# Cross-attention phases: order of ACT's transposed-activation step against the exponentials, and Pool's bias pre-adds spread over more groups

A Trainium2 kernel in raw Bass, reviewed for correctness before it was run.

## The reference

~~~python
import numpy as np
import jax
import jax.numpy as jnp
def _softmax(x, axis=-1):
    return jax.nn.softmax(x, axis=axis)
def _gelu(x):
    return jax.nn.gelu(x, approximate=True)
def _silu(x):
    return jax.nn.silu(x)
def _sigmoid(x):
    return jax.nn.sigmoid(x)
def _layernorm(x, axis=-1, eps=1e-05):
    m = jnp.mean(x, axis=axis, keepdims=True)
    v = jnp.var(x, axis=axis, keepdims=True)
    return (x - m) / jnp.sqrt(v + eps)
def _scatter_add(tgt, idx, src, axis=0):
    return tgt.at[idx].add(src)
def _segment_sum(src, seg, n):
    return jax.ops.segment_sum(src, seg, n)
kernel_name = 'mk_xattn_seq_d2_seqx_r2_5af85a'
def setup_inputs(seed: int=0):
    np.random.seed(seed)
    _w = jnp.asarray
    def _rec_inputs():
        import jax
        import jax.numpy as jnp
        _rk = jax.random.key(seed)
        x = -0.0002928 + 1 * jax.random.normal(jax.random.fold_in(_rk, 1), (16, 256, 512), jnp.float32)
        _lenS = 256 - jax.random.randint(jax.random.fold_in(_rk, 7), (16,), 0, max(1, 256 // 4) + 1, jnp.int32)
        _lenS2 = 256 - jax.random.randint(jax.random.fold_in(_rk, 8), (16,), 0, max(1, 256 // 4) + 1, jnp.int32)
        _ctx_1024P = jax.random.normal(jax.random.fold_in(_rk, 11), (16, 16, 512), jnp.float32)
        _ctx_1024c = jax.random.dirichlet(jax.random.fold_in(_rk, 511), 0.3 * jnp.ones((16,), jnp.float32), (16, 256))
        _ctx_1024t = jnp.einsum('bsk,bkd->bsd', _ctx_1024c, _ctx_1024P)
        _ctx_1024t = _ctx_1024t * jax.lax.rsqrt(jnp.mean(jnp.square(_ctx_1024t)) + 1e-12) * 0.953939
        ctx_1024 = -0.00232552 + 0.998121 * (_ctx_1024t + 0.3 * jax.random.normal(jax.random.fold_in(_rk, 611), (16, 256, 512), jnp.float32))
        return (x, ctx_1024)
    x, ctx_1024 = _rec_inputs()
    def _L0_xattn_setup():
        import jax, jax.numpy as jnp
        import numpy as np
        B, N, M, D, H = (2, 1024, 77, 512, 16)
        DH = D // H
        SCALE = DH ** (-0.5)
        EPS = 1e-05
        def _round_ste(x):
            return x + jax.lax.stop_gradient(jnp.round(x) - x)
        def _fq(x, delta, zp, n_bits):
            xi = _round_ste(x / delta) + zp
            xq = jnp.clip(xi, 0.0, 2.0 ** n_bits - 1.0)
            return (xq - zp) * delta
        def _ln(x, g, b):
            mu = jnp.mean(x, -1, keepdims=True)
            var = jnp.var(x, -1, keepdims=True)
            return (x - mu) * jax.lax.rsqrt(var + EPS) * g + b
        def _attn(x, ctx, wq, wk, wv, wo, bo, dq, dk, dv, dw):
            b, n, _ = x.shape
            m = ctx.shape[1]
            q = (x @ wq).reshape(b, n, H, DH).transpose(0, 2, 1, 3)
            k = (ctx @ wk).reshape(b, m, H, DH).transpose(0, 2, 1, 3)
            v = (ctx @ wv).reshape(b, m, H, DH).transpose(0, 2, 1, 3)
            sim = jnp.einsum('bhid,bhjd->bhij', _fq(q, dq, 128.0, 8), _fq(k, dk, 128.0, 8)) * SCALE
            attn = jax.nn.softmax(sim, axis=-1)
            out = jnp.einsum('bhij,bhjd->bhid', _fq(attn, dw, 0.0, 8), _fq(v, dv, 128.0, 8))
            out = out.transpose(0, 2, 1, 3).reshape(b, n, D)
            return out @ wo + bo
        key = jax.random.key(seed)
        ks = jax.random.split(key, 16)
        w = lambda k, s: jax.random.normal(k, s, jnp.float32) * 0.02
        d = lambda v: jnp.full((1,), v, jnp.float32)
        return {'x': jax.random.normal(ks[0], (B, N, D), jnp.float32), 'context': jax.random.normal(ks[1], (B, M, D), jnp.float32), 'ln1_g': jnp.ones((D,), jnp.float32), 'ln1_b': jnp.zeros((D,), jnp.float32), 'ln2_g': jnp.ones((D,), jnp.float32), 'ln2_b': jnp.zeros((D,), jnp.float32), 'ln3_g': jnp.ones((D,), jnp.float32), 'ln3_b': jnp.zeros((D,), jnp.float32), 'a1_wq': w(ks[2], (D, D)), 'a1_wk': w(ks[3], (D, D)), 'a1_wv': w(ks[4], (D, D)), 'a1_wo': w(ks[5], (D, D)), 'a1_bo': jnp.zeros((D,), jnp.float32), 'a2_wq': w(ks[6], (D, D)), 'a2_wk': w(ks[7], (D, D)), 'a2_wv': w(ks[8], (D, D)), 'a2_wo': w(ks[9], (D, D)), 'a2_bo': jnp.zeros((D,), jnp.float32), 'ff_w1': w(ks[10], (D, 8 * D)), 'ff_b1': jnp.zeros((8 * D,), jnp.float32), 'ff_w2': w(ks[11], (4 * D, D)), 'ff_b2': jnp.zeros((D,), jnp.float32), 'd_q1': d(0.02), 'd_k1': d(0.02), 'd_v1': d(0.02), 'd_w1': d(1.0 / 255.0), 'd_q2': d(0.02), 'd_k2': d(0.02), 'd_v2': d(0.02), 'd_w2': d(1.0 / 255.0)}
    _L0_xattn_all = _L0_xattn_setup()
    _L0_xattn_in = {k: v for k, v in _L0_xattn_all.items() if k in ('ln1_g', 'ln1_b', 'ln2_g', 'ln2_b', 'ln3_g', 'ln3_b', 'a1_wq', 'a1_wk', 'a1_wv', 'a1_wo', 'a1_bo', 'a2_wq', 'a2_wk', 'a2_wv', 'a2_wo', 'a2_bo', 'ff_w1', 'ff_b1', 'ff_w2', 'ff_b2', 'd_q1', 'd_k1', 'd_v1', 'd_w1', 'd_q2', 'd_k2', 'd_v2', 'd_w2')}
    del _L0_xattn_all
    def _L1_xattn_setup():
        import jax, jax.numpy as jnp
        import numpy as np
        NUM_HEADS = 8
        QK_CH = 512
        V_CH = 512
        Q_DIM = 512
        KV_DIM = 512
        EPS = 1e-05
        def layernorm(x, w, b):
            mu = jnp.mean(x, axis=-1, keepdims=True)
            var = jnp.mean(jnp.square(x - mu), axis=-1, keepdims=True)
            return (x - mu) * jax.lax.rsqrt(var + EPS) * w + b
        key = jax.random.key(seed)
        ks = jax.random.split(key, 8)
        B, Q, K = (8, 256, 2048)
        s = 0.02
        return {'hidden_states': jax.random.normal(ks[0], (B, Q, Q_DIM), jnp.float32), 'inputs': jax.random.normal(ks[1], (B, K, KV_DIM), jnp.float32), 'ln1_w': jnp.ones((Q_DIM,), jnp.float32), 'ln1_b': jnp.zeros((Q_DIM,), jnp.float32), 'ln2_w': jnp.ones((KV_DIM,), jnp.float32), 'ln2_b': jnp.zeros((KV_DIM,), jnp.float32), 'Wq': jax.random.normal(ks[2], (QK_CH, Q_DIM), jnp.float32) * s, 'bq': jnp.zeros((QK_CH,), jnp.float32), 'Wk': jax.random.normal(ks[3], (QK_CH, KV_DIM), jnp.float32) * s, 'bk': jnp.zeros((QK_CH,), jnp.float32), 'Wv': jax.random.normal(ks[4], (V_CH, KV_DIM), jnp.float32) * s, 'bv': jnp.zeros((V_CH,), jnp.float32)}
    _L1_xattn_all = _L1_xattn_setup()
    _L1_xattn_in = {k: v for k, v in _L1_xattn_all.items() if k in ('ln1_w', 'ln1_b', 'ln2_w', 'ln2_b', 'Wq', 'bq', 'Wk', 'bk', 'Wv', 'bv')}
    del _L1_xattn_all
    return {'x': x, 'ctx_1024': ctx_1024, 'L0_xattn_ln1_g': _L0_xattn_in['ln1_g'], 'L0_xattn_ln1_b': _L0_xattn_in['ln1_b'], 'L0_xattn_ln2_g': _L0_xattn_in['ln2_g'], 'L0_xattn_ln2_b': _L0_xattn_in['ln2_b'], 'L0_xattn_ln3_g': _L0_xattn_in['ln3_g'], 'L0_xattn_ln3_b': _L0_xattn_in['ln3_b'], 'L0_xattn_a1_wq': _L0_xattn_in['a1_wq'], 'L0_xattn_a1_wk': _L0_xattn_in['a1_wk'], 'L0_xattn_a1_wv': _L0_xattn_in['a1_wv'], 'L0_xattn_a1_wo': _L0_xattn_in['a1_wo'], 'L0_xattn_a1_bo': _L0_xattn_in['a1_bo'], 'L0_xattn_a2_wq': _L0_xattn_in['a2_wq'], 'L0_xattn_a2_wk': _L0_xattn_in['a2_wk'], 'L0_xattn_a2_wv': _L0_xattn_in['a2_wv'], 'L0_xattn_a2_wo': _L0_xattn_in['a2_wo'], 'L0_xattn_a2_bo': _L0_xattn_in['a2_bo'], 'L0_xattn_ff_w1': _L0_xattn_in['ff_w1'], 'L0_xattn_ff_b1': _L0_xattn_in['ff_b1'], 'L0_xattn_ff_w2': _L0_xattn_in['ff_w2'], 'L0_xattn_ff_b2': _L0_xattn_in['ff_b2'], 'L0_xattn_d_q1': _L0_xattn_in['d_q1'], 'L0_xattn_d_k1': _L0_xattn_in['d_k1'], 'L0_xattn_d_v1': _L0_xattn_in['d_v1'], 'L0_xattn_d_w1': _L0_xattn_in['d_w1'], 'L0_xattn_d_q2': _L0_xattn_in['d_q2'], 'L0_xattn_d_k2': _L0_xattn_in['d_k2'], 'L0_xattn_d_v2': _L0_xattn_in['d_v2'], 'L0_xattn_d_w2': _L0_xattn_in['d_w2'], 'L1_xattn_ln1_w': _L1_xattn_in['ln1_w'], 'L1_xattn_ln1_b': _L1_xattn_in['ln1_b'], 'L1_xattn_ln2_w': _L1_xattn_in['ln2_w'], 'L1_xattn_ln2_b': _L1_xattn_in['ln2_b'], 'L1_xattn_Wq': _L1_xattn_in['Wq'], 'L1_xattn_bq': _L1_xattn_in['bq'], 'L1_xattn_Wk': _L1_xattn_in['Wk'], 'L1_xattn_bk': _L1_xattn_in['bk'], 'L1_xattn_Wv': _L1_xattn_in['Wv'], 'L1_xattn_bv': _L1_xattn_in['bv']}
def reference(x, ctx_1024, L0_xattn_ln1_g, L0_xattn_ln1_b, L0_xattn_ln2_g, L0_xattn_ln2_b, L0_xattn_ln3_g, L0_xattn_ln3_b, L0_xattn_a1_wq, L0_xattn_a1_wk, L0_xattn_a1_wv, L0_xattn_a1_wo, L0_xattn_a1_bo, L0_xattn_a2_wq, L0_xattn_a2_wk, L0_xattn_a2_wv, L0_xattn_a2_wo, L0_xattn_a2_bo, L0_xattn_ff_w1, L0_xattn_ff_b1, L0_xattn_ff_w2, L0_xattn_ff_b2, L0_xattn_d_q1, L0_xattn_d_k1, L0_xattn_d_v1, L0_xattn_d_w1, L0_xattn_d_q2, L0_xattn_d_k2, L0_xattn_d_v2, L0_xattn_d_w2, L1_xattn_ln1_w, L1_xattn_ln1_b, L1_xattn_ln2_w, L1_xattn_ln2_b, L1_xattn_Wq, L1_xattn_bq, L1_xattn_Wk, L1_xattn_bk, L1_xattn_Wv, L1_xattn_bv):
    import jax
    import jax.numpy as jnp
    def _L0_xattn_ref(x, context, ln1_g, ln1_b, ln2_g, ln2_b, ln3_g, ln3_b, a1_wq, a1_wk, a1_wv, a1_wo, a1_bo, a2_wq, a2_wk, a2_wv, a2_wo, a2_bo, ff_w1, ff_b1, ff_w2, ff_b2, d_q1, d_k1, d_v1, d_w1, d_q2, d_k2, d_v2, d_w2):
        import jax, jax.numpy as jnp
        import numpy as np
        B, N, M, D, H = (2, 1024, 77, 512, 16)
        DH = D // H
        SCALE = DH ** (-0.5)
        EPS = 1e-05
        def _round_ste(x):
            return x + jax.lax.stop_gradient(jnp.round(x) - x)
        def _fq(x, delta, zp, n_bits):
            xi = _round_ste(x / delta) + zp
            xq = jnp.clip(xi, 0.0, 2.0 ** n_bits - 1.0)
            return (xq - zp) * delta
        def _ln(x, g, b):
            mu = jnp.mean(x, -1, keepdims=True)
            var = jnp.var(x, -1, keepdims=True)
            return (x - mu) * jax.lax.rsqrt(var + EPS) * g + b
        def _attn(x, ctx, wq, wk, wv, wo, bo, dq, dk, dv, dw):
            b, n, _ = x.shape
            m = ctx.shape[1]
            q = (x @ wq).reshape(b, n, H, DH).transpose(0, 2, 1, 3)
            k = (ctx @ wk).reshape(b, m, H, DH).transpose(0, 2, 1, 3)
            v = (ctx @ wv).reshape(b, m, H, DH).transpose(0, 2, 1, 3)
            sim = jnp.einsum('bhid,bhjd->bhij', _fq(q, dq, 128.0, 8), _fq(k, dk, 128.0, 8)) * SCALE
            attn = jax.nn.softmax(sim, axis=-1)
            out = jnp.einsum('bhij,bhjd->bhid', _fq(attn, dw, 0.0, 8), _fq(v, dv, 128.0, 8))
            out = out.transpose(0, 2, 1, 3).reshape(b, n, D)
            return out @ wo + bo
        h1 = _ln(x, ln1_g, ln1_b)
        x = _attn(h1, h1, a1_wq, a1_wk, a1_wv, a1_wo, a1_bo, d_q1, d_k1, d_v1, d_w1) + x
        h2 = _ln(x, ln2_g, ln2_b)
        x = _attn(h2, context, a2_wq, a2_wk, a2_wv, a2_wo, a2_bo, d_q2, d_k2, d_v2, d_w2) + x
        h3 = _ln(x, ln3_g, ln3_b)
        hg = h3 @ ff_w1 + ff_b1
        a, g = jnp.split(hg, 2, axis=-1)
        x = a * jax.nn.gelu(g, approximate=False) @ ff_w2 + ff_b2 + x
        return x
    def _L1_xattn_ref(hidden_states, inputs, ln1_w, ln1_b, ln2_w, ln2_b, Wq, bq, Wk, bk, Wv, bv):
        import jax, jax.numpy as jnp
        import numpy as np
        NUM_HEADS = 8
        QK_CH = 512
        V_CH = 512
        Q_DIM = 512
        KV_DIM = 512
        EPS = 1e-05
        def layernorm(x, w, b):
            mu = jnp.mean(x, axis=-1, keepdims=True)
            var = jnp.mean(jnp.square(x - mu), axis=-1, keepdims=True)
            return (x - mu) * jax.lax.rsqrt(var + EPS) * w + b
        B, Qlen, _ = hidden_states.shape
        Klen = inputs.shape[1]
        H = NUM_HEADS
        dqk = QK_CH // H
        dv = V_CH // H
        h = layernorm(hidden_states, ln1_w, ln1_b)
        x = layernorm(inputs, ln2_w, ln2_b)
        q = (h @ Wq.T + bq).reshape(B, Qlen, H, dqk).transpose(0, 2, 1, 3)
        k = (x @ Wk.T + bk).reshape(B, Klen, H, dqk).transpose(0, 2, 1, 3)
        v = (x @ Wv.T + bv).reshape(B, Klen, H, dv).transpose(0, 2, 1, 3)
        scores = jnp.einsum('bhqd,bhkd->bhqk', q, k) / jnp.sqrt(jnp.float32(dqk))
        probs = jax.nn.softmax(scores, axis=-1)
        ctx = jnp.einsum('bhqk,bhkd->bhqd', probs, v)
        ctx = ctx.transpose(0, 2, 1, 3).reshape(B, Qlen, H * dv)
        return hidden_states + ctx
    x = _L0_xattn_ref(x, ctx_1024, L0_xattn_ln1_g, L0_xattn_ln1_b, L0_xattn_ln2_g, L0_xattn_ln2_b, L0_xattn_ln3_g, L0_xattn_ln3_b, L0_xattn_a1_wq, L0_xattn_a1_wk, L0_xattn_a1_wv, L0_xattn_a1_wo, L0_xattn_a1_bo, L0_xattn_a2_wq, L0_xattn_a2_wk, L0_xattn_a2_wv, L0_xattn_a2_wo, L0_xattn_a2_bo, L0_xattn_ff_w1, L0_xattn_ff_b1, L0_xattn_ff_w2, L0_xattn_ff_b2, L0_xattn_d_q1, L0_xattn_d_k1, L0_xattn_d_v1, L0_xattn_d_w1, L0_xattn_d_q2, L0_xattn_d_k2, L0_xattn_d_v2, L0_xattn_d_w2)
    x = _L1_xattn_ref(x, ctx_1024, L1_xattn_ln1_w, L1_xattn_ln1_b, L1_xattn_ln2_w, L1_xattn_ln2_b, L1_xattn_Wq, L1_xattn_bq, L1_xattn_Wk, L1_xattn_bk, L1_xattn_Wv, L1_xattn_bv)
    return x
_drawn_inputs = setup_inputs
def setup_inputs(seed=0):
    import zlib
    import numpy as np
    out = dict(_drawn_inputs(seed))
    spreads = {'L0_xattn_ln1_g': (1.0, 0.6),
     'L0_xattn_ln1_b': (0.0, 0.358),
     'L0_xattn_ln2_g': (1.0, 0.6),
     'L0_xattn_ln2_b': (0.0, 0.8),
     'L0_xattn_ln3_g': (1.0, 0.2),
     'L0_xattn_ln3_b': (0.0, 0.488),
     'L0_xattn_a1_bo': (0.0, 0.1),
     'L0_xattn_a2_bo': (0.0, 0.1),
     'L0_xattn_ff_b1': (0.0, 0.1),
     'L0_xattn_ff_b2': (0.0, 0.1),
     'L1_xattn_ln1_w': (1.0, 0.6),
     'L1_xattn_ln1_b': (0.0, 0.8),
     'L1_xattn_ln2_w': (1.0, 0.2),
     'L1_xattn_ln2_b': (0.0, 0.1),
     'L1_xattn_bq': (0.0, 0.8),
     'L1_xattn_bk': (0.0, 0.8),
     'L1_xattn_bv': (0.0, 0.1)}
    factors = {'L0_xattn_a1_wq': 8.0,
     'L0_xattn_a1_wk': 8.0,
     'L0_xattn_a2_wq': 8.0,
     'L0_xattn_a2_wk': 8.0,
     'L1_xattn_Wq': 3.441,
     'L1_xattn_Wk': 3.392}
    for name, (base, spread) in spreads.items():
        noise = np.random.default_rng([zlib.crc32(name.encode()), seed]).standard_normal(out[name].shape)
        drawn = base * np.exp(spread * noise) if base else spread * noise
        out[name] = jnp.asarray(drawn.astype(out[name].dtype))
    for name, factor in factors.items():
        out[name] = (out[name] * factor).astype(out[name].dtype)
    return out
~~~

## The kernel before

This version passed the check below.

Parts that the change does not touch are left out, as marked.

~~~python
from contextlib import ExitStack
import concourse.bass as bass
from concourse import mybir
P = 128
ALU = mybir.AluOpType
ACT = mybir.ActivationFunctionType
F32 = mybir.dt.float32
BF16 = mybir.dt.bfloat16
F32R = mybir.dt.float32r
AX_X = mybir.AxisListType.X
B, TOK, D = 16, 256, 512
TT = TOK // P
KC = D // P
H0, DH0 = 16, 32
H1, DH1 = 8, 64
FF = 2048
FC = FF // P
GROUPS = H0 // 2
EPS = 1e-5
SCALE0 = DH0 ** -0.5
SCALE1 = DH1 ** -0.5
ROUND = 12582912.0
QMIN, QMAX, WMAX = -128.0, 127.0, 255.0
NAMES = ["x", "ctx_1024"] + ["L0_xattn_" + n for n in (
# ... lines 25 to 28 left out
def build(nc, t, out):
    ctx = ExitStack()
    def sb(stack, name, shape, dt=F32):
        return stack.enter_context(nc.sbuf_tensor(name, shape, dt))
    def ps(stack, name, shape, dt=F32):
        return stack.enter_context(nc.psum_tensor(name, shape, dt))
    def sem(name):
        return ctx.enter_context(nc.semaphore(name))
    with ctx:
# ... lines 38 to 40 left out
        mid = nc.dram_tensor("mid_dram", (B, P, TT, D), F32).ap()
# ... lines 42 to 81 left out
        N_CONSTS = 16 * (len(cols) + 1 + 4 + 8)
# ... lines 83 to 87 left out
        def ln_stats(dve, s, src, n):
# ... lines 89 to 92 left out
            for j in range(TT):
                nc.vector.bn_aggr(mv[:, j, :], bn[:, j, :]).then_inc(s["moments_done"], 1)
        def ln_rstd(pool, s, n):
            pool.wait_ge(s["moments_done"], TT * (n + 1))
            nc.gpsimd.tensor_tensor(vare[:], mv[:, :, 1], eps[:], ALU.add).then_inc(s["vare_done"], 1)
# ... lines 98 to 151 left out
        PHASE2_FILLS = {0: [("q1", 0)], 1: [("q1", 1)], 2: [("k1", 0)], 3: [("k1", 1)],
                        4: [("ctxT", 0), ("ctxT", 1), ("o1", 0)], 5: [("o1", 1)], 6: [("v1", 0)], 7: [("v1", 1)]}
        PHASE1_FILLS = {0: [("h2T", 0), ("h2T", 1), ("k2", 0)], 1: [("q2", 0)], 2: [("q2", 1)], 3: [("k2", 1)],
                        4: [("o2", 0)], 5: [("o2", 1)], 6: [("v2", 0)], 7: [("hT", 0), ("hT", 1), ("v2", 1)]}
        CTX_AT, HT_AT = 4, 7
        STATS_X_AT, XHAT_X_AT = 3, 5
# ... lines 158 to 163 left out
        FIRST_FILLS = without(PHASE1_FILLS, "o2")
        ORDER = {
            "first": both("hT@0", "q1@0", "k1@0", "v1@0", "ctxT", "o1", "hT@1", "q1@1", "k1@1", "v1@1")
            + listed(FIRST_FILLS),
            "loop": listed(PHASE2_FILLS, PHASE1_FILLS),
# ... lines 169 to 172 left out
        ROUNDS = B - 3
# ... lines 174 to 186 left out
        QUANTISED = ("q1", "k1", "v1", "q2", "k2", "v2")
# ... lines 188 to 198 left out
        class Phase:
# ... lines 200 to 202 left out
            def group(self, g):
                return GROUPS * self.n + g
            def steps(self, g):
                return self.fills.get(g, [])
        def at(stage, b, name, j):
            return (stage, b, name, j)
        def phase2(stage, b, n, fills, o_stage=None):
# ... lines 210 to 215 left out
            return Phase(1, n, stage, b, fills, (base - 4, base - 2), base,
                         (stage, b, "o2" if isinstance(b, int) and b == B - 1 else "o1", 1))
        def phase1(stage, b, n, fills):
            base = 18 + 12 * (b if stage == "loop" else ROUNDS)
            return Phase(0, n, stage, b, fills, (base + 3, base + 4), base + 6, (stage, b, "o2", 1))
        TURNED = ("hT", "h2T", "ctxT")
# ... lines 222 to 234 left out
        WEIGHTS = ("a1_wq", "a1_wk", "a1_wv", "a2_wk", "a2_wq", "a2_wv")
        W_CHUNKS = len(WEIGHTS) * KC
        STAGES = 2 * TT
        FIRST_CHUNKS = 3 * KC
        P_A = Phase(0, 0, "first", 0, {CTX_AT: both("ctxT")}, (3, 4), 6)
        P_B = Phase(0, 1, "first", -1, FIRST_FILLS, (9, 10), 12, ("first", 0, "o1", 1))
        P_Y = phase2("last", B - 2, 30, without(PHASE2_FILLS, "q1", "k1", "v1"))
        P_Z = phase2("last", B - 1, 31, {})
# ... lines 243 to 251 left out
        with ExitStack() as one:
# ... lines 253 to 280 left out
            S = [ps(one, f"S{i}", [P, 2, 2, TOK]) for i in range(2)]
            T = ps(one, "T", [P, 2, TT, TOK], BF16)
            O = ps(one, "O", [P, 2, TOK])
            PJ = [ps(one, f"PJ{i}", [P, 512]) for i in range(2)]
            ln = ln_sems("ln")
            w_staged = [sem(f"w_staged{i}") for i in range(STAGES)]
            w_high_done = sem("w_high_done")
# ... lines 288 to 292 left out
            ctx_loaded = sem("ctx_loaded")
            x_bo_done = sem("x_bo_done")
            x1_bo_done = sem("x1_bo_done")
            x2_stored = sem("x2_stored")
            pj_filled = [sem(f"pj_filled{i}") for i in range(2)]
# ... lines 298 to 328 left out
            def wait_emptied(eng, where):
                eng.wait_ge(pj_emptied[bank_of(where[0], *where[2:])], before(*where) + 1)
            def ln_x1(b):
                return 2 * b + 2 if not (isinstance(b, int) and b == B - 1) else 2 * b + 1
            def ln_x(b):
# ... lines 334 to 336 left out
            def pe_fill(pe, where):
# ... lines 338 to 343 left out
                if kind == "hT" or kind == "h2T":
                    seq = {"hT@0": 0, "hT@1": 1, "hT": b + 3, "h2T": b + 1}[name]
                    m = 0 if name == "hT@0" else (1 if name == "hT@1" else (ln_x(seq) if kind == "hT" else ln_x1(seq)))
                    pe.wait_ge(ln["xhat_done"], TT * (m + 1))
                    ins = transpose_chunks(PJ[bank], xhat, j)
                elif kind == "ctxT":
                    seq = 0 if stage == "first" else b + 1
                    pe.wait_ge(ctx_loaded, 16 * (seq + 1))
                    ins = transpose_chunks(PJ[bank], ctx_in, j)
                elif kind in ("o1", "o2"):
                    if stage == "first":
                        done = 1
                    elif name == "o2@15":
                        done = 32
                    elif stage == "last":
                        done = 30 if kind == "o1" else 31
                    else:
                        done = 2 * b + (2 if kind == "o1" else 3)
                    pe.wait_ge(oT_done, 2 * done)
                    if stage == "first":
                        pe.wait_ge(wo_loaded[0], 16)
                    ins = by_token(PJ[bank], wo[0 if kind == "o1" else 1], oT, j)
                else:
                    from_ctx = kind in ("k2", "v2")
# ... lines 368 to 400 left out
                    pe.wait_ge(quantised, ph.v_at)
                if g % (GROUPS // 2) == 0 and not (isinstance(ph.n, int) and ph.n == 0 and g == 0):
                    pe.wait_ge(oT_done, 2 * ph.n + g // (GROUPS // 2))
                for i in range(2):
                    h = 2 * g + i
                    r = DH0 * (h % 4)
                    for kc in range(TT):
                        ins = nc.tensor.matmul(O[r:r + DH0, (h // 4) % 2, :],
                                               vQ[ph.a][:, kc, h * DH0:(h + 1) * DH0],
                                               pT[:, g % 2, i, kc, :], start=(kc == 0), stop=(kc == TT - 1))
                ins.then_inc(pv_done, 1)
            def pe_phase(pe, ph, prev, nxt):
                for g in range(GROUPS):
                    if g + 1 < GROUPS:
                        pe_scores(pe, ph, g + 1)
                    elif nxt:
                        pe_scores(pe, nxt, 0)
                    fills = ph.steps(g)
                    for name, j in fills:
                        if kind_of(name) in ("hT", "h2T", "ctxT"):
                            pe_fill(pe, at(ph.stage, ph.b, name, j))
                    if g >= 2:
                        pe_transpose_probs(pe, ph, g - 2)
                    elif prev:
                        pe_transpose_probs(pe, prev, g + GROUPS - 2)
                    if g >= 3:
                        pe_pv(pe, ph, g - 3)
                    elif prev:
                        pe_pv(pe, prev, g + GROUPS - 3)
                    for name, j in fills:
                        if kind_of(name) not in ("hT", "h2T", "ctxT"):
                            pe_fill(pe, at(ph.stage, ph.b, name, j))
            def pe_drain(pe, ph):
                for g in range(3):
                    if g < 2:
                        pe_transpose_probs(pe, ph, g + GROUPS - 2)
                    pe_pv(pe, ph, g + GROUPS - 3)
            def act_shift(act, where):
                stage, b, name, j = where
                bank = bank_of(stage, name, j)
                wait_filled(act, where)
                n = quantised_before(*where)
                if not (isinstance(n, int) and n < 2):
                    act.wait_ge(quantised, n - 1)
                d = DELTA[kind_of(name)]
                nc.scalar.activation(shifted[:, bank, :], PJ[bank][:], ACT.Identity, bias=round_col[:, 0:1],
                                     scale=inv[:, d:d + 1]).then_inc(pj_emptied[bank], 1)
            def parts_of(where):
                return ctxT if kind_of(where[2]) == "ctxT" else hT
            def act_transposed(act, where):
                stage, b, name, j = where
                n = turned_before(*where)
                wait_filled(act, where)
                if not (isinstance(n, int) and n == 0):
                    act.wait_ge(turned_low_done, 2 * n)
                if kind_of(name) == "ctxT":
                    nc.scalar.copy(turned[:, 0:2, :], PJ[0][:].rearrange("p (c n) -> p c n", c=2)).then_inc(
                        pj_emptied[0], 1)
                else:
                    i = "2" if kind_of(name) == "h2T" else "1"
                    affine_act(turned, PJ[0], 0, cols[f"ln{i}_g"], cols[f"ln{i}_b"], pj_emptied[0])
                wait_emptied(act, where)
                nc.scalar.copy(parts_of(where)[:, 0, 0:2, :], turned[:, 0:2, :]).then_inc(turned_high_done, 1)
            def act_exp(act, ph, g):
                n = ph.group(g)
                s = g % 2
                act.wait_ge(bias_done, n + 1)
                if not (isinstance(n, int) and n < 2):
                    act.wait_ge(prob_quantised, n - 1)
                for i in range(4):
                    nc.scalar.activation(e[:, s, i, :], S[s][:, i // 2, i % 2, :], ACT.Exp, bias=bias[:, s, i:i + 1],
                                         scale=qk_scale[:, ph.a:ph.a + 1],
                                         accum_out=sums[:, s, i:i + 1]).then_inc(exp_done, 1)
            def act_pT(act, ph, g):
                n = ph.group(g)
                act.wait_ge(prob_transposed, n + 1)
                if not (isinstance(n, int) and n < 2):
                    act.wait_ge(pv_done, n - 1)
                nc.scalar.copy(pT[:, g % 2], T[:]).then_inc(pT_done, 1)
            def act_oT(act, ph, half):
                act.wait_ge(pv_done, ph.group((half + 1) * GROUPS // 2))
                if half == 0 and ph.o_fill:
                    wait_filled(act, ph.o_fill)
                nc.scalar.activation(oT[:, 2 * half:2 * half + 2, :], O[:], ACT.Copy,
                                     scale=wv_scale[:, ph.a:ph.a + 1]).then_inc(oT_done, 1)
            def late(ph, prev, g):
                p, s = (ph, g - 1) if g else (prev, GROUPS - 1)
                if p is None:
                    return []
                return [at(p.stage, p.b, n, j) for n, j in p.steps(s) if kind_of(n) not in ("hT", "h2T", "ctxT")]
            def transposed(ph, g, j):
                return [at(ph.stage, ph.b, n, i) for n, i in ph.steps(g)
                        if kind_of(n) in ("hT", "h2T", "ctxT") and i == j]
            def act_phase(act, ph, prev):
                for g in range(GROUPS):
                    if ph is P_A:
                        for c in chunks_beside(g):
                            act_weight_high(act, c)
                    for where in late(ph, prev, g):
                        if kind_of(where[2]) in QUANTISED:
                            act_shift(act, where)
                    if g == 7:
                        act_oT(act, ph, 0)
                    if g == 3 and prev:
                        act_oT(act, prev, 1)
                    act_exp(act, ph, g)
                    for where in transposed(ph, g, 0):
                        act_transposed(act, where)
                    if g >= 2:
                        act_pT(act, ph, g - 2)
                    elif prev:
                        act_pT(act, prev, g + GROUPS - 2)
            def act_drain(act, ph):
                for where in late(None, ph, 0):
                    act_shift(act, where)
                for g in range(2):
                    act_pT(act, ph, g + GROUPS - 2)
                act_oT(act, ph, 1)
            def dve_clip(dve, where):
                stage, b, name, j = where
                bank = bank_of(stage, name, j)
                wait_emptied(dve, where)
                nc.vector.tensor_scalar(shifted[:, bank, :], shifted[:, bank, :], ROUND + QMAX, ROUND + QMIN,
                                        ALU.min, ALU.max).then_inc(clipped, 1)
            def dve_unshift(dve, where):
                stage, b, name, j = where
                n = quantised_before(*where)
                bank = bank_of(stage, name, j)
                dst = DEST[kind_of(name)]
                dst = dst[:, j, :] if name[0] == "v" else dst[:, 2 * j:2 * j + 2, :].rearrange("p c n -> p (c n)")
                dve.wait_ge(clipped, n + 1)
                nc.vector.tensor_scalar(dst, shifted[:, bank, :], ROUND, None, ALU.subtract).then_inc(quantised, 1)
            def dve_quantise(dve, where):
                dve_clip(dve, where)
                dve_unshift(dve, where)
            def dve_transposed(dve, where):
                stage, b, name, j = where
                n = turned_before(stage, b, name, 0)
                wait_filled(dve, where)
                if kind_of(name) == "ctxT":
                    nc.vector.tensor_copy(turned[:, 2:4, :], PJ[1][:].rearrange("p (c n) -> p c n", c=2)).then_inc(
                        pj_emptied[1], 1)
                else:
                    i = "2" if kind_of(name) == "h2T" else "1"
                    affine_dve(turned, PJ[1], 1, cols[f"ln{i}_g"], cols[f"ln{i}_b"], pj_emptied[1])
                wait_emptied(dve, where)
                parts = parts_of(where)
                nc.vector.tensor_copy(parts[:, 0, 2:4, :], turned[:, 2:4, :]).then_inc(turned_high_done, 1)
                dve.wait_ge(turned_high_done, 2 * (n + 1))
                nc.vector.tensor_tensor(parts[:, 1, 2:4, :], turned[:, 2:4, :], parts[:, 0, 2:4, :],
                                        ALU.subtract).then_inc(turned_low_done, 1)
            def dve_max(dve, ph, g):
                dve.wait_ge(scores_done, ph.group(g) + 1)
                nc.vector.tensor_reduce(negmax[:, g % 2, :], S[g % 2][:].rearrange("p i q n -> p (i q) n"), AX_X,
                                        ALU.max, negate=True).then_inc(max_done, 1)
            def dve_probs(dve, ph, g, fills=()):
                n = ph.group(g)
                s = g % 2
                dve.wait_ge(dsum_done, n + 1)
                nc.vector.reciprocal(rsum[:, s, :], dsum[:, s, :]).then_inc(rsum_done, 1)
                for where in fills:
                    dve_clip(dve, where)
                dve.wait_ge(rsum_done, n + 1)
                for i in range(4):
                    nc.vector.tensor_scalar(e[:, s, i, :], e[:, s, i, :], rsum[:, s, i:i + 1], WMAX, ALU.mult,
                                            ALU.min).then_inc(prob_scaled, 1)
                for where in fills:
                    dve_unshift(dve, where)
                dve.wait_ge(prob_scaled, 4 * (n + 1))
                if not (isinstance(n, int) and n < 2):
                    dve.wait_ge(prob_transposed, n - 1)
                nc.vector.tensor_scalar(pq[:, s], e[:, s], ROUND, ROUND, ALU.add,
                                        ALU.subtract).then_inc(prob_quantised, 1)
            def dve_residual(dve, where):
                stage, b, name, j = where
                seq = {"first": 0, "last": B - 1 if name in ("o1", "o2@15") else B - 2}.get(
                    stage, b + 1 if name == "o1" else b)
                wait_filled(dve, where)
                if name == "o1":
                    if j == 0:
                        dve.wait_ge(x_bo_done, seq + 1)
                        if stage != "first":
                            dve.wait_ge(x1_bo_done, seq)
                    src, dst = x_bo, x1
                else:
                    if j == 0:
                        dve.wait_ge(x1_bo_done, seq + 1)
                    src, dst = x2, x2
                nc.vector.tensor_tensor(dst[:, j, :], PJ[j][:], src[:, j, :], ALU.add).then_inc(pj_emptied[j], 1)
            def dve_ln_x1(dve, stage, b, m):
                for j in range(TT):
                    wait_emptied(dve, (stage, b, "o1", j))
                ln_stats(dve, ln, x1, m)
            def dve_phase(dve, ph, prev, nxt):
                for g in range(GROUPS):
                    if ph is P_A:
                        for c in chunks_beside(g):
                            dve_weight_low(dve, c)
                    if g + 1 < GROUPS:
                        dve_max(dve, ph, g + 1)
                    elif nxt:
                        dve_max(dve, nxt, 0)
                    for where in transposed(ph, g, 1):
                        dve_transposed(dve, where)
                    fills = [f for f in late(ph, prev, g) if kind_of(f[2]) in QUANTISED]
                    if g:
                        dve_probs(dve, ph, g - 1, fills)
                    elif prev:
                        dve_probs(dve, prev, GROUPS - 1, fills)
                    for where in late(ph, prev, g):
                        if kind_of(where[2]) not in QUANTISED:
                            dve_residual(dve, where)
                    if ("o1", 1) in ph.steps(5):
                        if g == 6:
                            dve_ln_x1(dve, ph.stage, ph.b, ln_x1(ph.b + 1))
                        if g == 7:
                            ln_xhat(dve, ln, x1, xhat, ln_x1(ph.b + 1))
                    if ("hT", 1) in ph.steps(HT_AT):
                        if g == STATS_X_AT:
                            dve.wait_ge(x_loaded, 16 * (ph.b + 4))
                            ln_stats(dve, ln, x_in, ln_x(ph.b + 3))
                        if g == XHAT_X_AT:
                            ln_xhat(dve, ln, x_in, xhat, ln_x(ph.b + 3))
            def dve_drain(dve, ph):
                dve_probs(dve, ph, GROUPS - 1)
                for where in late(None, ph, 0):
                    dve_quantise(dve, where)
            def pool_bias(pool, ph, g):
                pool.wait_ge(max_done, ph.group(g) + 1)
                nc.gpsimd.tensor_tensor(bias[:, g % 2, :], negmax[:, g % 2, :], qk_scale4[:, ph.a, :],
                                        ALU.mult).then_inc(bias_done, 1)
            def pool_dsum(pool, ph, g):
                pool.wait_ge(exp_done, 4 * (ph.group(g) + 1))
                nc.gpsimd.tensor_tensor(dsum[:, g % 2, :], sums[:, g % 2, :], delta_w4[:, ph.a, :],
                                        ALU.mult).then_inc(dsum_done, 1)
            def pool_x_bo(pool, b):
                pool.wait_ge(x_loaded, 16 * (b + 1))
                for j in range(TT):
                    ins = nc.gpsimd.tensor_tensor(x_bo[:, j, :], x_in[:, j, :], rows["a1_bo"][:], ALU.add)
                ins.then_inc(x_bo_done, 1)
            def pool_x1_bo(pool, b):
                pool.wait_ge(x2_stored, 16 * b + 1)
                for j in range(TT):
                    ins = nc.gpsimd.tensor_tensor(x2[:, j, :], x1[:, j, :], rows["a2_bo"][:], ALU.add)
                ins.then_inc(x1_bo_done, 1)
            def pool_turned_low(pool, where):
                n = turned_before(*where)
                pool.wait_ge(turned_high_done, 2 * (n + 1))
                parts = parts_of(where)
                nc.gpsimd.tensor_tensor(parts[:, 1, 0:2, :], turned[:, 0:2, :], parts[:, 0, 0:2, :],
                                        ALU.subtract).then_inc(turned_low_done, 1)
            def pool_phase(pool, ph, nxt):
                for g in range(GROUPS):
                    if g + 1 < GROUPS:
                        pool_bias(pool, ph, g + 1)
                    elif nxt:
                        pool_bias(pool, nxt, 0)
                    for where in transposed(ph, g, 0):
                        pool_turned_low(pool, where)
                    if ph.a == 1 and g == 2 and ("o1", 1) in ph.steps(5):
                        pool_x1_bo(pool, ph.b)
                    pool_dsum(pool, ph, g)
                    if g == 6 and ("o1", 1) in ph.steps(5):
                        ln_rstd(pool, ln, ln_x1(ph.b + 1))
                        if ph.stage != "last":
                            for j in range(TT):
                                wait_emptied(pool, (ph.stage, ph.b, "o1", j))
                            pool_x_bo(pool, ph.b + 2)
                    if g == STATS_X_AT and ("hT", 1) in ph.steps(HT_AT):
                        ln_rstd(pool, ln, ln_x(ph.b + 3))
            DELTA = {"q1": 0, "k1": 1, "v1": 2, "q2": 4, "k2": 5, "v2": 6}
            DEST = {"q1": qT[0], "k1": kT[0], "v1": vQ[0], "q2": qT[1], "k2": kT[1], "v2": vQ[1]}
            HEAVY0 = [("first", 0, n, j) for n in ("q1@0", "k1@0", "v1@0") for j in range(2)]
            HEAVY1 = [("first", 0, n, j) for n in ("q1@1", "k1@1", "v1@1") for j in range(2)]
            TAIL = [("last", B - 2, n, j) for g in range(GROUPS)
                    for n, j in without(PHASE1_FILLS, "hT", "o2").get(g, [])]
            with nc.Block() as block:
                @block.sync
                def _(sp):
                    sp.dma_start(x_in[:], x_v[0]).then_inc(x_loaded, 16)
                    load_consts(sp)
                    sp.dma_start(ctx_in[:], ctx_v[0]).then_inc(ctx_loaded, 16)
                    for c in range(W_CHUNKS):
                        if c >= STAGES:
                            sp.wait_ge(w_low_done, c - STAGES + 1)
                        k = c % KC
                        sp.dma_start(stage_of(c), t[WEIGHTS[c // KC]][k * P:(k + 1) * P, :]).then_inc(
                            w_staged[c % STAGES], 16)
                        if c == FIRST_CHUNKS:
                            sp.dma_start(wo[0][:], w_view(t["a1_wo"])).then_inc(wo_loaded[0], 16)
                    sp.dma_start(wo[1][:], w_view(t["a2_wo"])).then_inc(wo_loaded[1], 16)
                    sp.wait_ge(ln["xhat_done"], TT)
                    sp.wait_ge(x_bo_done, 1)
                    sp.dma_start(x_in[:], x_v[1]).then_inc(x_loaded, 16)
                    wait_filled(sp, ("first", 0, "ctxT", 1))
                    sp.dma_start(ctx_in[:], ctx_v[1]).then_inc(ctx_loaded, 16)
                    sp.wait_ge(ln["xhat_done"], 2 * TT)
                    sp.wait_ge(x_bo_done, 2)
                    sp.dma_start(x_in[:], x_v[2]).then_inc(x_loaded, 16)
                    def store(stage, b, name="o2"):
                        for j in range(TT):
                            wait_emptied(sp, (stage, b, name, j))
                        sp.dma_start(mid[B - 1 if name == "o2@15" else b], x2[:]).then_inc(x2_stored, 16)
                    with sp.Fori(0, ROUNDS) as b:
                        sp.wait_ge(x_bo_done, b + 3)
                        sp.dma_start(x_in[:], x_v[b + 3]).then_inc(x_loaded, 16)
                        wait_filled(sp, ("loop", b, "ctxT", 1))
                        sp.dma_start(ctx_in[:], ctx_v[b + 2]).then_inc(ctx_loaded, 16)
                        store("loop", b)
                    wait_filled(sp, ("peeled", ROUNDS, "ctxT", 1))
                    sp.dma_start(ctx_in[:], ctx_v[B - 1]).then_inc(ctx_loaded, 16)
                    store("peeled", ROUNDS)
                    store("last", B - 2)
                    store("last", B - 1, "o2@15")
                    sp.wait_ge(x2_stored, 16 * B + 1)
                @block.gpsimd
                def _(pool):
                    nc.gpsimd.memset(ident[:], 0.0).then_inc(ident_zeroed, 1)
                    pool.wait_ge(ident_zeroed, 1)
                    nc.gpsimd.affine_select(out=ident[:], in_=ident[:], compare_op=ALU.not_equal, fill=1.0, base=0,
                                            pattern=[[-1, P]], channel_multiplier=1).then_inc(ident_ready, 1)
                    nc.gpsimd.memset(neghalf[:], -0.5).then_inc(consts_set, 1)
                    nc.gpsimd.memset(credit[:], 0.0).then_inc(x2_stored, 1)
                    nc.gpsimd.memset(eps[:], EPS).then_inc(consts_set, 1)
                    pool.wait_ge(consts_set, 2)
                    ln_rstd(pool, ln, 0)
                    pool_turned_low(pool, ("first", 0, "hT@0", 0))
                    pool.wait_ge(consts_loaded, N_CONSTS)
                    pool_x_bo(pool, 0)
                    pool.wait_ge(scales_ready, 10)
                    pool_bias(pool, P_A, 0)
                    pool_phase(pool, P_A, None)
                    ln_rstd(pool, ln, 1)
                    for j in range(TT):
                        wait_emptied(pool, ("first", 0, "o1", j))
                    pool_x_bo(pool, 1)
                    pool_turned_low(pool, ("first", 0, "hT@1", 0))
                    ln_rstd(pool, ln, 2)
                    prev, two_, one_ = round_phases("loop", 0)
                    pool_bias(pool, P_B, 0)
                    pool_phase(pool, P_B, two_)
                    with pool.Fori(0, ROUNDS) as b:
                        prev, two_, one_ = round_phases("loop", b)
                        pool_phase(pool, two_, one_)
                        pool_phase(pool, one_, phase2("loop", b + 1, 2 * b + 4, {}))
                    prev, two_, one_ = round_phases("peeled", ROUNDS)
                    pool_phase(pool, two_, one_)
                    pool_phase(pool, one_, P_Y)
                    pool_phase(pool, P_Y, None)
                    pool_turned_low(pool, ("last", B - 2, "h2T", 0))
                    pool_x1_bo(pool, B - 1)
                    pool_bias(pool, P_Z, 0)
                    pool_phase(pool, P_Z, None)
                @block.vector
                def _(dve):
                    nc.vector.memset(round_col[:], ROUND).then_inc(scales_ready, 1)
                    dve.wait_ge(x_loaded, 16)
                    ln_stats(dve, ln, x_in, 0)
                    ln_xhat(dve, ln, x_in, xhat, 0)
                    dve.wait_ge(ident_ready, 1)
                    nc.vector.tensor_copy(ident16[:], ident[:]).then_inc(ident16_ready, 1)
                    dve.wait_ge(consts_loaded, N_CONSTS)
                    nc.vector.reciprocal(inv[:], deltas[:]).then_inc(scales_ready, 1)
                    for a in range(2):
                        d = 4 * a
                        nc.vector.tensor_tensor(qk[:, a:a + 1], deltas[:, d:d + 1], deltas[:, d + 1:d + 2],
                                                ALU.mult).then_inc(products_ready, 1)
                        nc.vector.tensor_tensor(wv_scale[:, a:a + 1], deltas[:, d + 2:d + 3], deltas[:, d + 3:d + 4],
                                                ALU.mult).then_inc(scales_ready, 1)
                        nc.vector.tensor_copy(delta_w4[:, a, :], deltas[:, d + 3:d + 4].to_broadcast([P, 4]))\
                            .then_inc(scales_ready, 1)
                    dve.wait_ge(products_ready, 2)
                    nc.vector.tensor_scalar(qk_scale[:], qk[:], SCALE0, None, ALU.mult).then_inc(scales_ready, 1)
# ... lines 774 to 786 left out
                    dve.wait_ge(x_loaded, 32)
                    ln_stats(dve, ln, x_in, 1)
                    dve_probs(dve, P_A, GROUPS - 1)
                    ln_xhat(dve, ln, x_in, xhat, 1)
                    for j in range(TT):
                        dve_residual(dve, ("first", 0, "o1", j))
                    dve_transposed(dve, ("first", 0, "hT@1", 1))
                    dve_ln_x1(dve, "first", 0, 2)
                    for where in HEAVY1:
                        dve_quantise(dve, where)
                    ln_xhat(dve, ln, x1, xhat, 2)
                    prev, two_, one_ = round_phases("loop", 0)
                    dve_max(dve, P_B, 0)
# ... lines 800 to 853 left out
                def _(pe):
# ... lines 855 to 862 left out
                    pe_drain(pe, P_A)
                    for name in ("o1", "hT@1"):
                        for j in range(2):
                            pe_fill(pe, ("first", 0, name, j))
# ... lines 867 to 890 left out
        HC = FC // 2
        with ExitStack() as both_halves:
            w2 = {n: sb(both_halves, "w_" + n, [P, KC, D]) for n in ("Wq", "Wk", "Wv")}
            part = nc.dram_tensor("part_dram", (B, P, TT, D), F32).ap()
            late_w_loaded = sem("late_w_loaded")
            def feed_forward_half(half, attends, tag, two):
# ... lines 897 to 925 left out
                AG = [ps(two, f"AG{i}{tag}", [P, 512]) for i in range(2)]
                Y = [ps(two, f"Y{i}{tag}", [P, 512]) for i in range(2)]
                XT = [ps(two, f"XT{i}{tag}", [P, 512]) for i in range(2)]
                S4, T4 = (bank[:].rearrange("p (t n) -> p t n", t=TT) for bank in XT)
                if attends:
                    O4 = [ps(two, f"O4{i}", [P, 512]) for i in range(2)]
                ln4 = ln_sems("ln" + tag)
                up_staged = [sem(f"up_staged{i}{tag}") for i in range(2)]
                down_staged = [sem(f"down_staged{i}{tag}") for i in range(2)]
# ... lines 935 to 962 left out
                STATS_AT, TURN_AT = (4, None) if attends else (3, 6)
                BASE_UNIT = 16 if attends else 1
                FILLS = (0, 1, 2, 3) + (("k", "v", "q") if attends else ())
                def fill2(b, name):
                    return len(FILLS) * b + FILLS.index(name)
                LNS = ("cT", "h3T'", "h4T") if attends else ("h3T'",)
# ... lines 969 to 1288 left out
                def pool_sequence2(pool, b, last=False):
                    for f in range(HC):
# ... lines 1291 to 1293 left out
                        if f == 1 and attends:
                            ln_rstd(pool, ln4, ln_no(b, "cT", last))
                        if f == STATS_AT and not last:
                            ln_rstd(pool, ln4, ln_no(b, "h3T'"))
                    if attends:
                        ln_rstd(pool, ln4, ln_no(b, "h4T", last))
                        if not last:
                            pool_h3_low(pool, b + 1)
# ... lines 1302 to 1308 left out
                with nc.Block() as block:
# ... lines 1310 to 1373 left out
                    def _(pool):
                        nc.gpsimd.memset(credit[:], 0.0).then_inc(stored, 1)
                        ln_rstd(pool, ln4, 0)
                        pool_h3_low(pool, 0)
                        pool_sequence2(pool, 0)
# ... lines 1379 to 1447 left out
def kernel(**inputs):
# ... lines 1449 to 1454 left out
    for name, a in layout(inputs).items():
        arrays[f"in_{name}_dram"] = a
        t[name] = nc.dram_tensor(f"in_{name}_dram", a.shape, _mybir.dt.from_np(a.dtype), kind="ExternalInput").ap()
    out = nc.dram_tensor("out_dram", (B, TOK, D), F32, kind="ExternalOutput").ap()
# ... lines 1459 to 1462 left out
~~~

## The change

The change lets ACT evacuate the transposed activations (`hT`, `h2T`, `ctxT`) before it starts the group's four exponentials, so that DVE and Pool get the high part earlier and PE's projection fills are not held behind softmax work. On Pool it cuts the two residual-plus-bias pre-adds into one token tile per group: `x2 = x1 + a2_bo` at groups 2 and 3, `x_bo = x_in + a1_bo` at groups 6 and 7. Each tile comes after that group's `pool_dsum`, so the softmax denominators are no longer delayed by two long adds in a row. The completion semaphores still count once per sequence, on the last tile.

~~~diff
--- before.py
+++ after.py
@@ -502,11 +502,11 @@
                     if g == 7:
                         act_oT(act, ph, 0)
                     if g == 3 and prev:
                         act_oT(act, prev, 1)
-                    act_exp(act, ph, g)
                     for where in transposed(ph, g, 0):
                         act_transposed(act, where)
+                    act_exp(act, ph, g)
                     if g >= 2:
                         act_pT(act, ph, g - 2)
                     elif prev:
                         act_pT(act, prev, g + GROUPS - 2)
@@ -632,18 +632,20 @@
             def pool_dsum(pool, ph, g):
                 pool.wait_ge(exp_done, 4 * (ph.group(g) + 1))
                 nc.gpsimd.tensor_tensor(dsum[:, g % 2, :], sums[:, g % 2, :], delta_w4[:, ph.a, :],
                                         ALU.mult).then_inc(dsum_done, 1)
-            def pool_x_bo(pool, b):
+            def pool_x_bo(pool, b, tiles=range(TT)):
                 pool.wait_ge(x_loaded, 16 * (b + 1))
-                for j in range(TT):
+                for j in tiles:
                     ins = nc.gpsimd.tensor_tensor(x_bo[:, j, :], x_in[:, j, :], rows["a1_bo"][:], ALU.add)
-                ins.then_inc(x_bo_done, 1)
-            def pool_x1_bo(pool, b):
+                    if j == TT - 1:
+                        ins.then_inc(x_bo_done, 1)
+            def pool_x1_bo(pool, b, tiles=range(TT)):
                 pool.wait_ge(x2_stored, 16 * b + 1)
-                for j in range(TT):
+                for j in tiles:
                     ins = nc.gpsimd.tensor_tensor(x2[:, j, :], x1[:, j, :], rows["a2_bo"][:], ALU.add)
-                ins.then_inc(x1_bo_done, 1)
+                    if j == TT - 1:
+                        ins.then_inc(x1_bo_done, 1)
             def pool_turned_low(pool, where):
                 n = turned_before(*where)
                 pool.wait_ge(turned_high_done, 2 * (n + 1))
                 parts = parts_of(where)
@@ -656,17 +658,19 @@
                     elif nxt:
                         pool_bias(pool, nxt, 0)
                     for where in transposed(ph, g, 0):
                         pool_turned_low(pool, where)
-                    if ph.a == 1 and g == 2 and ("o1", 1) in ph.steps(5):
-                        pool_x1_bo(pool, ph.b)
                     pool_dsum(pool, ph, g)
-                    if g == 6 and ("o1", 1) in ph.steps(5):
-                        ln_rstd(pool, ln, ln_x1(ph.b + 1))
-                        if ph.stage != "last":
-                            for j in range(TT):
-                                wait_emptied(pool, (ph.stage, ph.b, "o1", j))
-                            pool_x_bo(pool, ph.b + 2)
+                    if ("o1", 1) in ph.steps(5):
+                        if g in (2, 3):
+                            pool_x1_bo(pool, ph.b, [g - 2])
+                        if g == 6:
+                            ln_rstd(pool, ln, ln_x1(ph.b + 1))
+                            if ph.stage != "last":
+                                for j in range(TT):
+                                    wait_emptied(pool, (ph.stage, ph.b, "o1", j))
+                        if g in (6, 7) and ph.stage != "last":
+                            pool_x_bo(pool, ph.b + 2, [g - 6])
                     if g == STATS_X_AT and ("hT", 1) in ph.steps(HT_AT):
                         ln_rstd(pool, ln, ln_x(ph.b + 3))
             DELTA = {"q1": 0, "k1": 1, "v1": 2, "q2": 4, "k2": 5, "v2": 6}
             DEST = {"q1": qT[0], "k1": kT[0], "v1": vQ[0], "q2": qT[1], "k2": kT[1], "v2": vQ[1]}
~~~

## The check

The check is the build for the chip, then a run in the instruction-level simulator with its race detector on. The run must end, and the outputs must be finite and agree with the reference within bounds. The ways it can end:

A. it passes
B. a data race: two accesses to the same memory (SBUF, PSUM or DRAM) that nothing orders, a PSUM bank conflict among them
C. a semaphore race: a wait that different increments can meet, or an increment or clear that is not ordered with a wait and can change what the wait sees
D. deadlock or hang: instructions wait on each other for ever, whether the build finds the cycle, the simulator stops, or the run times out
E. NaN or inf turns up in an output or on the way
F. wrong values: finite, but they differ from the reference by more than the check allows
G. a read of memory that was never written or still holds another tile's data, or an access out of bounds
H. the build refuses the kernel: no space, an operand or instruction that the hardware rules do not allow, or a check of the builder such as low-precision accumulation
I. the chip stops the program with an error

## The review, before the run

**Deadlock from the ACT reorder (highest risk).** ACT's queue is strictly in order. `act_transposed` at step g now blocks `act_exp(g)`, so nothing it waits for may need exp(g).

- `wait_filled` needs PE's step-g fill. PE issues that fill after `pe_scores(ph, g + 1)` and before `pe_transpose_probs(ph, g - 2)`.
- Scores g+1 reuse `S[(g+1)%2]`, last held by group g-1. Exp(g-1) ran one ACT step earlier.
- PE's earlier steps need `act_pT(g-4)` or older, and `act_oT(prev, 1)` at step 3. These precede this point on ACT.

The steps that carry transposes, one by one:

- Phase 2, step 4 (`ctxT`). The last bank user is `("k1", 1)` from step 3. `act_shift` empties it at the start of ACT step 4, still ahead of `act_transposed`.
- Phase 1, step 0 (`h2T`). `xhat` comes from DVE's phase-2 step 7, which needs `dve_probs` of group 6 and `ln_rstd` at Pool step 6. Neither needs the new phase's exp(0). Scores 1 need the previous phase's exp(7), already issued.
- Phase 1, step 7 (`hT`). `("v2", 0)` is shifted first in the same ACT step. `("o2", 1)` is emptied by DVE at step 6. `xhat` was made at DVE step 5. The next phase's scores 0 need exp(6) and the projections quantised by step 4.
- `P_A` step 4 and `P_B` step 0; `P_B` step 7 goes as phase 1, step 7, without `("o2", 1)`. `act_weight_high` still precedes, so DVE's `dve_weight_low` is released. Scores 1 of `P_B` need only `P_A`'s last exponentials.

`turned_low_done >= 2 * n` concerns the previous transposition only. DVE's and Pool's halves of that one lie in earlier steps.

**Races from the ACT reorder.** `turned[:, 0:2]` is protected by `turned_low_done`. `hT` and `ctxT` are overwritten only after the new PE transposes complete. The TensorE page of the Trainium skill says matmuls complete in program order, so earlier readers of those buffers are finished. `act_transposed` touches nothing that exp's waits were guarding. `turned_high_done` cannot mix trips, because ACT's next increment needs both low halves of the last. The order of `act_shift` against `act_transposed`, and so the `pj_emptied` counts, is unchanged.

**Dropped `ph.a == 1`.** `("o1", 1)` at step 5 occurs only in `PHASE2_FILLS` and in the copy used for `P_Y`, all phases with a = 1. `P_A`, `P_B`, phase 1 and `P_Z` have none, so no extra call appears.

**`x1_bo_done`.** It gets one increment per sequence, on `j == TT - 1` at g = 3; the default `range(TT)` calls also give one. The wait `x1_bo_done >= seq` before DVE overwrites `x1` at step 5 therefore covers both tiles. In round b it needs b+1 increments, and Pool reaches that at step 3 after dsum(3), before exp(5) matters. Both tiles of `x2` wait for the earlier store through `x2_stored >= 16 * b + 1`.

**`x_bo_done`.** Tile 0 comes at g = 6 after both `wait_emptied` on `o1`, tile 1 at g = 7, and the increment comes with tile 1. SP's `wait_ge(x_bo_done, b + 3)` therefore cannot reload `x_in` between the tiles. The next use of that load is phase 1 step 3, and no cycle runs back to Pool step 7. The count is two in the prologue, 13 in the loop and one peeled, 16 in all; `P_Y` is excluded by `ph.stage != "last"`.

**Increment on the last tile only.** By the GPSIMD page of the Trainium skill, each Pool core finishes its share of one instruction before the next and completion needs all eight. The last tile's increment therefore covers the earlier tile, and the tiles are disjoint.

**Shapes, numerics, build.** Operands and arithmetic are identical, with no new buffer. There are only two repeated symbolic waits per round on Pool.

**Least trust:** the ACT–PE–DVE ring at phase-1 steps 7 and 0, where `pe_scores`, partly out of view, must not ask for the current exp. Two `S` slots make group g-1 the natural wait.

Chances: A 0.87, B 0.03, C 0.02, D 0.05, E 0.005, F 0.01, G 0.005, H 0.01, I 0.00.

Forecast: A

## The result

The version passed the check.

## An earlier try

An earlier version of this change deadlocked:

~~~text
DeadlockException: Deadlock detected!
simulate(): machine quiescent with 18 timeline(s) still parked — deadlock:
  core 0 I-10171: parked on SemWait { wait: SyncWait { sync_type: semaphore, id: 124, ant_name: Some("x_bo_done"), wait_mode: sem_ge_reg, wait_value: None, wait_reg: Some("SP_tmp_138") }, receive_overhead_ns: 0 }
  core 0 I-1038: parked on SemWait { wait: SyncWait { sync_type: semaphore, id: 128, ant_name: Some("pj_filled1"), wait_mode: sem_ge_imm, wait_value: Some(14), wait_reg: None }, receive_overhead_ns: 7 }
  core 0 I-1039: parked on DeviceAcquire { device: Engine { engine: DVE, component: WAIT_STAGE }, role: OTHER, parts: DeviceParts { mask: 65535, mode: 0 } }
  core 0 I-1041: parked on DeviceAcquire { device: Engine { engine: DVE, component: WAIT_STAGE }, role: OTHER, parts: DeviceParts { mask: 65535, mode: 0 } }
  core 0 I-1043: parked on DeviceAcquire { device: Engine { engine: DVE, component: WAIT_STAGE }, role: OTHER, parts: DeviceParts { mask: 65535, mode: 0 } }
  core 0 I-1045: parked on DeviceAcquire { device: Engine { engine: DVE, component: WAIT_STAGE }, role: OTHER, parts: DeviceParts { mask: 65535, mode: 0 } }
[cut]
~~~

From that version to this one:

~~~diff
--- before.py
+++ after.py
@@ -490,28 +490,28 @@
                 return [at(p.stage, p.b, n, j) for n, j in p.steps(s) if kind_of(n) not in ("hT", "h2T", "ctxT")]
             def transposed(ph, g, j):
                 return [at(ph.stage, ph.b, n, i) for n, i in ph.steps(g)
                         if kind_of(n) in ("hT", "h2T", "ctxT") and i == j]
             def act_phase(act, ph, prev):
                 for g in range(GROUPS):
                     if ph is P_A:
                         for c in chunks_beside(g):
                             act_weight_high(act, c)
+                    for where in late(ph, prev, g):
+                        if kind_of(where[2]) in QUANTISED:
+                            act_shift(act, where)
                     if g == 7:
                         act_oT(act, ph, 0)
                     if g == 3 and prev:
                         act_oT(act, prev, 1)
                     for where in transposed(ph, g, 0):
                         act_transposed(act, where)
                     act_exp(act, ph, g)
-                    for where in late(ph, prev, g):
-                        if kind_of(where[2]) in QUANTISED:
-                            act_shift(act, where)
                     if g >= 2:
                         act_pT(act, ph, g - 2)
                     elif prev:
                         act_pT(act, prev, g + GROUPS - 2)
             def act_drain(act, ph):
                 for where in late(None, ph, 0):
                     act_shift(act, where)
                 for g in range(2):
                     act_pT(act, ph, g + GROUPS - 2)
@@ -627,51 +627,55 @@
                     dve_quantise(dve, where)
             def pool_bias(pool, ph, g):
                 pool.wait_ge(max_done, ph.group(g) + 1)
                 nc.gpsimd.tensor_tensor(bias[:, g % 2, :], negmax[:, g % 2, :], qk_scale4[:, ph.a, :],
                                         ALU.mult).then_inc(bias_done, 1)
             def pool_dsum(pool, ph, g):
                 pool.wait_ge(exp_done, 4 * (ph.group(g) + 1))
                 nc.gpsimd.tensor_tensor(dsum[:, g % 2, :], sums[:, g % 2, :], delta_w4[:, ph.a, :],
                                         ALU.mult).then_inc(dsum_done, 1)
-            def pool_x_bo(pool, b):
+            def pool_x_bo(pool, b, tiles=range(TT)):
                 pool.wait_ge(x_loaded, 16 * (b + 1))
-                for j in range(TT):
+                for j in tiles:
                     ins = nc.gpsimd.tensor_tensor(x_bo[:, j, :], x_in[:, j, :], rows["a1_bo"][:], ALU.add)
-                ins.then_inc(x_bo_done, 1)
-            def pool_x1_bo(pool, b):
+                    if j == TT - 1:
+                        ins.then_inc(x_bo_done, 1)
+            def pool_x1_bo(pool, b, tiles=range(TT)):
                 pool.wait_ge(x2_stored, 16 * b + 1)
-                for j in range(TT):
+                for j in tiles:
                     ins = nc.gpsimd.tensor_tensor(x2[:, j, :], x1[:, j, :], rows["a2_bo"][:], ALU.add)
-                ins.then_inc(x1_bo_done, 1)
+                    if j == TT - 1:
+                        ins.then_inc(x1_bo_done, 1)
             def pool_turned_low(pool, where):
                 n = turned_before(*where)
                 pool.wait_ge(turned_high_done, 2 * (n + 1))
                 parts = parts_of(where)
                 nc.gpsimd.tensor_tensor(parts[:, 1, 0:2, :], turned[:, 0:2, :], parts[:, 0, 0:2, :],
                                         ALU.subtract).then_inc(turned_low_done, 1)
             def pool_phase(pool, ph, nxt):
                 for g in range(GROUPS):
                     if g + 1 < GROUPS:
                         pool_bias(pool, ph, g + 1)
                     elif nxt:
                         pool_bias(pool, nxt, 0)
                     for where in transposed(ph, g, 0):
                         pool_turned_low(pool, where)
-                    if ph.a == 1 and g == 2 and ("o1", 1) in ph.steps(5):
-                        pool_x1_bo(pool, ph.b)
                     pool_dsum(pool, ph, g)
-                    if g == 6 and ("o1", 1) in ph.steps(5):
-                        ln_rstd(pool, ln, ln_x1(ph.b + 1))
-                        if ph.stage != "last":
-                            for j in range(TT):
-                                wait_emptied(pool, (ph.stage, ph.b, "o1", j))
-                            pool_x_bo(pool, ph.b + 2)
+                    if ("o1", 1) in ph.steps(5):
+                        if g in (2, 3):
+                            pool_x1_bo(pool, ph.b, [g - 2])
+                        if g == 6:
+                            ln_rstd(pool, ln, ln_x1(ph.b + 1))
+                            if ph.stage != "last":
+                                for j in range(TT):
+                                    wait_emptied(pool, (ph.stage, ph.b, "o1", j))
+                        if g in (6, 7) and ph.stage != "last":
+                            pool_x_bo(pool, ph.b + 2, [g - 6])
                     if g == STATS_X_AT and ("hT", 1) in ph.steps(HT_AT):
                         ln_rstd(pool, ln, ln_x(ph.b + 3))
             DELTA = {"q1": 0, "k1": 1, "v1": 2, "q2": 4, "k2": 5, "v2": 6}
             DEST = {"q1": qT[0], "k1": kT[0], "v1": vQ[0], "q2": qT[1], "k2": kT[1], "v2": vQ[1]}
             HEAVY0 = [("first", 0, n, j) for n in ("q1@0", "k1@0", "v1@0") for j in range(2)]
             HEAVY1 = [("first", 0, n, j) for n in ("q1@1", "k1@1", "v1@1") for j in range(2)]
             TAIL = [("last", B - 2, n, j) for g in range(GROUPS)
                     for n, j in without(PHASE1_FILLS, "hT", "o2").get(g, [])]
             with nc.Block() as block:
~~~

## Which parts matter

Each of these was run through the same check:

- the change without its part at lines 506 to 509 (from `act_exp(act, ph, g)`) of the kernel before: passed the check
- the change without its part at lines 660 to 668 (from `if ph.a == 1 and g == 2 and ("o1", 1) in ph.steps(5):`) of the kernel before: passed the check

## Why

**ACT order, the riskiest place.** `act_transposed` now precedes `act_exp`, and ACT's queue is in order. At phase-1 step 7, `act_transposed` waits through `wait_filled(act, where)` for PE's `("hT", 0)` in `PJ[0]`. `PHASE1_FILLS` puts `("v2", 0)` at step 6. If the bank follows `j`, that is the fill before it in `PJ[0]`. ACT empties it with `act_shift`, which `late` places in ACT step 7. In this version the `act_shift` loop stands at the top of the step, before `act_transposed`, so `PJ[0]` is freed before ACT asks for the next fill.

**The small slip that breaks it.** The earlier try had `act_transposed`, then `act_exp`, then the `act_shift` loop. In code order within step 7, ACT reaches the wait for `("hT", 0)` first, and the release of `PJ[0]` stands behind it. PE cannot put `("hT", 0)` into a bank that still holds `("v2", 0)`. ACT waits for PE, and PE waits for a later ACT instruction.

The tool text fits. DVE is parked on `pj_filled1` for 14. The ten names in `both(...)` of `"first"` give ten fills of bank 1. The listed fills add `("h2T", 1)`, one of the two `q2` fills, `("k2", 1)` and then `("hT", 1)` as the fourteenth. That is the fill `dve_transposed` awaits in `P_B`'s step 7, and PE issues it after `("hT", 0)`.

**The runs isolate the order.** With the Pool part at lines 660 to 668 left out, the change passed. That run has the new `act_transposed`/`act_exp` order and calls both pre-adds with the default `range(TT)`, which emits the old two-tile pair with one increment. It differs from the deadlocked try in effect only by where `act_shift` stands. The run without the ACT part passed too, so the Pool split does not lean on the new ACT order.

**Exponentials behind the transposes.** Holding exp(g) behind the turned activations is safe only if PE's step-g transposes do not need exp(g). In `pe_phase` they come after `pe_scores(pe, ph, g + 1)` and before `pe_transpose_probs(pe, ph, g - 2)`. With two `S` slots, scores g+1 should need exp(g-1), issued one ACT step earlier. The body of `pe_scores` is left out; the pass supports this reading.

**Pool split, `x1`/`x2`.** Tile 0 is added at g = 2 and tile 1 at g = 3, and `x1_bo_done` rises only at `if j == TT - 1:`. DVE waits `x1_bo_done` for `seq` before overwriting `x1`, at the residual that follows step 4's `("o1", 0)`. An increment per tile would have doubled the count and let that wait pass early in later rounds. With an increment on tile 0, that wait would no longer have covered tile 1's read of `x1`; what order remained would have come from `dsum_done` of group 4, which DVE awaits before that residual. Neither slip was run.

**Pool split, `x_bo`/`x_in`.** Both `wait_emptied` calls stay at g = 6, ahead of both tiles in Pool's queue, so DVE has finished reading `x_bo`. SP reloads `x_in` only after `x_bo_done`, which now comes with tile 1 at g = 7. The count is two before the loop, 13 in it and one in the peeled round; `ph.stage != "last"` excludes `P_Y`.

**Dropped `ph.a == 1`.** In the code shown, `("o1", 1)` at step 5 exists only in `PHASE2_FILLS` and the copy for `P_Y`, so the shorter test selects the same phases; the body of `round_phases` is left out.

**Not settled.** `bank_of` and the start of `pe_fill` are left out. That banks follow `j`, and that PE waits for the emptied bank, are inferences that fit the count of 14. No run shows whether the change is faster.

## On a chip

The pass leaves open whether one increment on the last Pool tile also covers the earlier tile on a chip. The GPSIMD page of the Trainium skill has each core finish its share of one instruction before starting the next, and both tiles stay on the same partitions, so this is an inference from that page and the code. Nothing shown gives a chip run or a timing.

## The review in hindsight

The forecast of a pass was right. The deciding step was "`("v2", 0)` is shifted first in the same ACT step." This is the order that the earlier try lacked, and the review placed its least trust at phase-1 steps 7 and 0.

There is a real flaw in the note on step 4. The closing paragraph tied its distrust to `pe_scores`, which is partly out of view, and that was a fair open point. The resource that decided the earlier try was most likely the projection bank `PJ[0]`, shared by `("v2", 0)` and `("hT", 0)`.

For step 4 the review wrote "The last bank user is `("k1", 1)` from step 3." If the bank follows `j`, as the count of 14 on `pj_filled1` suggests, `("ctxT", 0)` follows `("k1", 0)` from step 2, and `("k1", 1)` holds the other bank. The conclusion there was unaffected. On the same reading of the banks, writing the fills down per bank from `PHASE2_FILLS` and `PHASE1_FILLS` would have shown step 7 as the one transposing step whose bank 0 is released in the same ACT step.

## What to carry to other kernels

When work is reordered on an in-order engine, list for each wait that moved forward which buffer the awaited producer needs, and find the instruction that frees it. If the same engine frees it, that release must stand earlier in the engine's own code; here moving the release behind the wait was the difference between a deadlock and a pass. When a loop is spread over several steps, check that its completion increment still fires once, on the last piece, that the engine's completion of the last piece also covers the earlier ones, and that the guarding waits still precede the first piece.
